# A change to a kernel

A Trainium2 kernel in raw Bass. Each change is traced through the code before it is run; then its result is given, and at the end why.

## The inputs

The reference program's inputs, by name, type and shape:

~~~text
L0_attn_hidden_states: float32 [1, 1024, 512]
L0_attn_W_in: float32 [2048, 512]
L0_attn_conv_w: float32 [1024, 4]
L0_attn_conv_b: float32 [1024]
L0_attn_Wx: float32 [64, 1024]
L0_attn_dt_ln_w: float32 [32]
L0_attn_b_ln_w: float32 [16]
L0_attn_c_ln_w: float32 [16]
L0_attn_Wdt: float32 [1024, 32]
L0_attn_dt_bias: float32 [1024]
L0_attn_A: float32 [1024, 16]
L0_attn_D_param: float32 [1024]
L0_attn_W_out: float32 [512, 1024]
L0_ffn_weight: float32 [512, 512]
L0_ffn_lora_A: float32 [8, 512, 16]
L0_ffn_lora_B: float32 [8, 16, 512]
L0_ffn_gw1: float32 [32, 512]
L0_ffn_gb1: float32 [32]
L0_ffn_ln_gamma: float32 [32]
L0_ffn_ln_beta: float32 [32]
L0_ffn_gw2: float32 [8, 32]
L0_ffn_gb2: float32 [8]
L0_c: float32 [1, 512]
L0_wmod: float32 [512, 3072]
~~~

## The kernel

This version passes the check below. Parts that the changes do not touch are left out, as marked.

~~~python
from contextlib import ExitStack
import concourse.bass as bass
from concourse import mybir
F32 = mybir.dt.float32
U32 = mybir.dt.uint32
ALU = mybir.AluOpType
ACT = mybir.ActivationFunctionType
AX_X = mybir.AxisListType.X
P = 128
T = 1024
H = 512
D = 1024
NS = 16
R = 32
KW = 4
NE, TOPK, ER, GH = 8, 2, 16, 32
# ... lines 17 to 19 left out
TC = 256
CHUNKS = T // TC
TT = TC // P
NT = T // P
KH = H // P
KD = D // P
PAIRS = KD // 2
# ... lines 27 to 29 left out
N_DRIVE, N_DECAY, N_BREP = 3, 2, 2
NB = 2
XW = R + 2 * NS
CW, CB, DP, AC = 0, KD * KW, KD * KW + KD, KD * KW + 2 * KD
DCOLS = AC + NS * KD
R_LN, R_GB1, R_GAM, R_BET, R_GB2 = 0, XW, XW + GH, XW + 2 * GH, XW + 3 * GH
ROWS = R_GB2 + NE
SA, CA, GA, SB, CBM, GB = range(6)
# ... lines 38 to 67 stand in the diff
                rows_d, c_d, w_mod, ident_d, iota_d, out):
    jobs = plan_jobs()
    b_scratch = nc.dram_tensor("b_scratch", (CHUNKS, NS, TC), F32, kind="Internal").ap()
    x2_scratch = nc.dram_tensor("x2_scratch", (T, H), F32, kind="Internal").ap()
    with ExitStack() as ctx:
        def sb(name, shape, dt=F32):
            return ctx.enter_context(nc.sbuf_tensor(name, shape, dt))
        def sem(name):
            return ctx.enter_context(nc.semaphore(name))
        wu = sb("wu", [P, KH, D])
        wg = sb("wg", [P, KH, D])
        wo = sb("wo", [P, KD, H])
        wf = sb("wf", [P, KH, H])
        wla = sb("wla", [P, KH, NE * ER])
        wlb = sb("wlb", [P, H])
        wx = sb("wx", [P, KD, XW])
        wdt = sb("wdt", [R + 1, D])
        wg1 = sb("wg1", [P, KH, GH])
        wg2 = sb("wg2", [GH, NE])
# ... lines 87 to 90 left out
        ones = sb("ones", [P, P])
        ccol = sb("ccol", [P, 3, KH])
        mcol = sb("mcol", [P, 4, KH])
        gar = sb("gar", [P, H])
        gbr = sb("gbr", [P, H])
        big = sb("big", [P, 6, KD * TC])
        wmod = big[:, :, :].rearrange("p a b -> p (a b)").rearrange("p (k n) -> p k n", k=KH)
# ... lines 98 to 104 stand in the diff
        xin = sb("xin", [P, TT, H])
        xn = sb("xn", [P, TT, H])
        hT = [sb(f"hT{i}", [P, KH, TC]) for i in range(2)]
        upre = [sb(f"upre{i}", [P, 2, KW - 1 + TC]) for i in range(2)]
        halo = sb("halo", [P, KD, KW - 1])
        xh = sb("xh", [P, KD, TC])
# ... lines 111 to 113 left out
        ghT = upre[1][0:GH, 1, 0:TC]
# ... lines 115 to 119 left out
        delta = sb("delta", [P, KD, TC])
        du = sb("du", [P, KD, TC])
# ... lines 122 to 125 left out
        mv = sb("mv", [P, TT, 2])
        rstd = sb("rstd", [P, TT, 1])
        mhalf = sb("mhalf", [P, 8])
        xres = sb("xres", [P, TT, H])
# ... lines 130 to 136 stand in the diff
        gh = sb("gh", [P, TT, GH])
        gates = sb("gates", [P, TT, NE])
        lt = sb("lt", [P, NT, NE * ER])
        cbc = lt[:, 0:KH, :]
        topv = sb("topv", [P, NT, 8])
# ... lines 142 to 150 left out
        stT = [ctx.enter_context(nc.psum_tensor(f"stT{i}", [P, KD * P], F32)) for i in range(2)]
        bank_ready = [sem(f"bank_ready{i}") for i in range(SIDE)]
        bank_free = [sem(f"bank_free{i}") for i in range(SIDE)]
        loads = ["c", "consts", "wm0", "wm1", "wm2", "wu", "wx", "wg", "wo", "wf", "small", "lora"]
        loaded = {n: sem(f"ld_{n}") for n in loads}
        n_load = {}
        xin_loaded, xres_loaded = sem("xin_loaded"), sem("xres_loaded")
        x2_stored, x2_back = sem("x2_stored"), sem("x2_back")
        out_stored = [sem(f"out_stored{i}") for i in range(4)]
        b_stored = sem("b_stored")
# ... lines 161 to 167 stand in the diff
        ssT_ready, ms_ready, rinv_ready, ssn_ready = sem("ssT_ready"), sem("ms_ready"), sem("rinv_ready"), sem("ssn_ready")
        bT_ready, dtT_ready = sem("bT_ready"), sem("dtT_ready")
        log_ready, delta_ready, du_ready = sem("log_ready"), sem("delta_ready"), sem("du_ready")
# ... lines 171 to 177 stand in the diff
        ghT_ready = sem("ghT_ready")
        lt_ready, hot_ready, diff_ready, ediff_ready = sem("lt_ready"), sem("hot_ready"), sem("diff_ready"), sem("ediff_ready")
        lw_ready, lwT_ready, fin_ready = sem("lw_ready"), sem("lwT_ready"), sem("fin_ready")
        def psum(name):
            return side[jobs[name][0]]
        def wait_job(eng, name):
            bank, nth = jobs[name]
            eng.wait_ge(bank_ready[bank], nth)
        def free(name):
            return bank_free[jobs[name][0]]
        class Chain:
            def __init__(self, eng, s):
                self.eng, self.s, self.n = eng, s, 0
            def __call__(self, ins):
                self.n += 1
                ins.then_inc(self.s, 1)
                self.eng.wait_ge(self.s, self.n)
        def wait_load(eng, name):
            eng.wait_ge(loaded[name], 16 * n_load[name])
        def xn_front(c):
            return TT * (c + 1 + max(0, c - 2))
        def xn_back(c):
            return TT * (min(c + 3, CHUNKS) + c + 1)
        def slots():
            for c in range(-1, CHUNKS + 1):
# ... lines 203 to 217 stand in the diff
            def load(group, dst, src):
# ... lines 219 to 228 stand in the diff
            load("wu", wu[:], w_in_u)
            load("wx", wx[:], w_x)
# ... lines 231 to 236 stand in the diff
                    sp.dma_start(xin[:], xt[c + 2]).then_inc(xin_loaded, 16)
                if c >= 1 and slot == 0:
                    if c >= 2:
                        sp.wait_ge(x2_stored, 16 * (c - 1))
                    sp.dma_start(xres[:], xt[c - 1]).then_inc(xres_loaded, 16)
                if c + 1 < CHUNKS and slot == 13:
                    sp.wait_ge(bT_ready, c + 2)
                    sp.dma_start(b_scratch[c + 1], bT[R:R + NS, :]).then_inc(b_stored, 16)
                g = c * NS + slot + 2
                if g % NB == 0 and 0 <= g < UNITS:
                    j = g // NB
                    if g % NS == 0:
                        sp.wait_ge(b_stored, 16 * (g // NS + 1))
                    if j >= N_BREP:
                        sp.wait_ge(drive_ready, NB * (j - N_BREP) + NB)
# ... lines 252 to 273 stand in the diff
            for i in range(4):
                sp.wait_ge(out_stored[i], 16 * NT // 4)
        @block.tensor
        def _(pe):
            def begin(name):
                bank, nth = jobs[name]
                if nth > 1:
                    pe.wait_ge(bank_free[bank], nth - 1)
# ... lines 282 to 301 stand in the diff
                    ps = begin(job(j))
                    for k in range(2):
                        for t in range(TT):
                            f = (2 * j + k) * P
                            last = pe.transpose(ps[:, k * TC + t * P:k * TC + (t + 1) * P],
                                                src[:, t, f:f + P], ident[:])
                    end(job(j), last)
            def project_pair(name, weights, q, rhs):
                ps = begin(name)
                for i in range(2):
                    d0 = (2 * q + i) * P
                    for k in range(KH):
                        last = pe.matmul(ps[:, i * TC:(i + 1) * TC], weights[:, k, d0:d0 + P], rhs[:, k, :],
                                         start=(k == 0), stop=(k == KH - 1))
                end(name, last)
            def front(c, stage):
                if stage == "lnT":
                    pe.wait_ge(xn_ready, xn_front(c))
                    turn_tokens(lambda j: f"lnT{j}.{c}", xn)
                if stage[0] == "u":
                    pe.wait_ge(hT_ready, KH * (c + 1))
                    project_pair(f"{stage}.{c}", wu, int(stage[1]), hT[c % 2])
                if stage == "xp":
                    ps = begin(f"xp.{c}")
                    pe.wait_ge(u_ready, 2 * (c + 1))
                    for k in range(KD):
                        last = pe.matmul(ps[0:XW, 0:TC], wx[:, k, :], u[c % 2][:, k, :],
                                         start=(k == 0), stop=(k == KD - 1))
                    end(f"xp.{c}", last)
                if stage == "xpT":
                    ps = begin(f"xpT.{c}")
                    pe.wait_ge(ssT_ready, c + 1)
                    for t in range(TT):
                        last = pe.transpose(ps[:, t * XW:(t + 1) * XW], ssT[:, t * P:(t + 1) * P],
                                            ident[0:XW, 0:XW])
                    end(f"xpT.{c}", last)
                if stage == "dbT":
                    ps = begin(f"dbT.{c}")
                    pe.wait_ge(ssn_ready, c + 1)
                    for t in range(TT):
                        last = pe.transpose(ps[0:R + NS, t * P:(t + 1) * P], ssn[c % 2][:, t, 0:R + NS], ident[:])
                    end(f"dbT.{c}", last)
                if stage == "dt":
                    pe.wait_ge(dtT_ready, c + 1)
                    for q in range(PAIRS):
                        ps = begin(f"dt{q}.{c}")
                        for i in range(2):
                            d0 = (2 * q + i) * P
                            last = pe.matmul(ps[:, i * TC:(i + 1) * TC], wdt[:, d0:d0 + P], dtT[:, :],
                                             start=True, stop=True)
                        end(f"dt{q}.{c}", last)
            def back(c, stage):
                if stage == "y":
                    pe.wait_ge(added, TT * NS * (c + 1))
                    for q in range(PAIRS):
                        ps = begin(f"y{q}.{c}")
                        for i in range(2):
                            for t in range(TT):
                                d0 = (2 * q + i) * P
                                last = pe.transpose(ps[:, i * TC + t * P:i * TC + (t + 1) * P],
                                                    acc[:, t, d0:d0 + P], ident[:])
                        end(f"y{q}.{c}", last)
                if stage in ("g0", "g1", "g2", "g3"):
                    wait_load(pe, "wg")
                    project_pair(f"{stage}.{c}", wg, int(stage[1]), hT[c % 2])
# ... lines 367 to 373 stand in the diff
                                         start=(k == 0), stop=(k == KD - 1))
                    if not first:
                        end(f"o{t}.{c}", last)
                if stage == "l2T":
                    pe.wait_ge(xn_ready, xn_back(c))
                    turn_tokens(lambda j: f"l2T{j}.{c}", xn)
                if stage == "gh":
                    ps = begin(f"gh.{c}")
                    pe.wait_ge(h2T_ready, KH * (c + 1))
                    wait_load(pe, "small")
                    wait_load(pe, "lora")
                    for t in range(TT):
                        for k in range(KH):
                            last = pe.matmul(ps[:, t * GH:(t + 1) * GH], h2T[:, k, t * P:(t + 1) * P],
                                             wg1[:, k, :], start=(k == 0), stop=(k == KH - 1))
                    end(f"gh.{c}", last)
                if stage == "la":
                    ps = begin(f"la.{c}")
                    for t in range(TT):
                        for k in range(KH):
                            last = pe.matmul(ps[:, t * P:(t + 1) * P], h2T[:, k, t * P:(t + 1) * P],
                                             wla[:, k, :], start=(k == 0), stop=(k == KH - 1))
                    end(f"la.{c}", last)
# ... lines 397 to 403 stand in the diff
                    end(f"m{t}.{c}", last)
                if stage == "ghT":
                    ps = begin(f"ghT.{c}")
                    pe.wait_ge(gh_ready, c + 1)
                    for t in range(TT):
                        last = pe.transpose(ps[0:GH, t * P:(t + 1) * P], gh[:, t, :], ident[:])
                    end(f"ghT.{c}", last)
                if stage == "gt":
                    ps = begin(f"gt.{c}")
                    pe.wait_ge(ghT_ready, c + 1)
                    for t in range(TT):
                        last = pe.matmul(ps[:, t * NE:(t + 1) * NE], ghT[:, t * P:(t + 1) * P], wg2[:, :],
                                         start=True, stop=True)
                    end(f"gt.{c}", last)
# ... lines 418 to 434 stand in the diff
                        k = TT * g + t
                        pe.wait_ge(scanned, g + 1)
                        if k >= 2:
                            pe.wait_ge(added, k - 1)
                        for d in range(KD):
                            last = pe.transpose(stT[k % 2][:, d * P:(d + 1) * P],
                                                drive[g % N_DRIVE][:, d, t * P:(t + 1) * P], ident[:])
                        last.then_inc(turned, 1)
            ps = begin("count")
            pe.wait_ge(hot_ready, 1)
            for t in range(NT):
                last = pe.matmul(ps[:, 0:TOPK * NE], ones[:], hot[:, t, :, :].rearrange("p k e -> p (k e)"),
# ... lines 447 to 449 left out
            for j in range(2):
                ps = begin(f"lwT{j}")
                for i in range(NT // 2):
                    last = pe.transpose(ps[:, i * P:(i + 1) * P], lw[:, j * NT // 2 + i, :], ident[:])
                end(f"lwT{j}", last)
            for t in range(NT):
                ps = begin(f"lo{t}")
                pe.wait_ge(lwT_ready, t // (NT // 2) + 1)
                end(f"lo{t}", pe.matmul(ps[:, :], lwT[:, t, :], wlb[:, :], start=True, stop=True))
        @block.scalar
        def _(act):
# ... lines 461 to 470 left out
            def front(c, stage):
# ... lines 472 to 510 left out
                if stage == "dbT":
# ... lines 512 to 515 left out
                    act.activation(dtT[0:R, :], psum(name)[0:R, 0:TC], ACT.Copy).then_inc(dtT_ready, 1)
                    act.activation(bT[R:R + NS, :], psum(name)[R:R + NS, 0:TC], ACT.Copy).then_inc(bT_ready, 1)
                    act.wait_ge(dtT_ready, c + 1)
                    act.wait_ge(bT_ready, c + 1)
                    act.sem_inc(free(name), 1)
                if stage == "log":
                    act.wait_ge(u_ready, 2 * (c + 1))
                    log = xh[:, :, :].rearrange("p d t -> p (d t)")
                    for q in range(PAIRS):
                        wait_job(act, f"dt{q}.{c}")
                        ins = act.activation(log[:, q * 512:(q + 1) * 512], psum(f"dt{q}.{c}")[:, :], ACT.Abs)
                        ins.then_inc(act_chain, 1)
                    act.wait_ge(act_chain, 5 * c + 4)
                    act.activation(log, log, ACT.Exp, scale=-1.0).then_inc(act_chain, 1)
                    act.wait_ge(act_chain, 5 * c + 5)
                    act.activation(log, log, ACT.Ln, bias=1.0).then_inc(log_ready, 1)
                if stage == "first" and c >= 1:
                    act.wait_ge(first_ready, c)
                    act.activation(inj[c % 2][:], inj[c % 2][:], ACT.Exp).then_inc(first_exp, 1)
            def back(c, stage):
# ... lines 536 to 542 stand in the diff
                if stage == "l2T":
                    if c == 0:
                        act.wait_ge(mcol_ready, 2)
                    evacuate_norm.n = KH * c
                    evacuate_norm(lambda j: f"l2T{j}.{c}", h2T, 2, h2T_ready)
                if stage == "la":
                    wait_job(act, f"la.{c}")
                    act.activation(lt[:, TT * c:TT * c + TT, :].rearrange("p t n -> p (t n)"),
                                   psum(f"la.{c}")[:, 0:TT * P], ACT.Copy).then_inc(lt_ready, 1)
                    act.wait_ge(lt_ready, c + 1)
                    act.sem_inc(free(f"la.{c}"), 1)
                if stage == "ghT":
                    wait_job(act, f"ghT.{c}")
                    act.activation(ghT[:, :], psum(f"ghT.{c}")[0:GH, 0:TC], ACT.Copy).then_inc(ghT_ready, 1)
                    act.wait_ge(ghT_ready, c + 1)
# ... lines 558 to 578 stand in the diff
                    if g == 0:
                        act.wait_ge(consts_set, 2)
                    if n == 0:
                        act.wait_ge(delta_ready, PAIRS * (cc + 1))
                    if g >= N_DECAY:
                        act.wait_ge(scanned, g - N_DECAY + 1)
                    for d in range(KD):
                        ins = act.activation(decay[g % N_DECAY][:, d, 1:], delta[:, d, 1:], ACT.Exp,
                                             scale=dcols[:, AC + n * KD + d:AC + n * KD + d + 1])
                    ins.then_inc(decay_ready, 1)
# ... lines 589 to 593 left out
            for j in range(2):
                wait_job(act, f"lwT{j}")
                half = NT // 2
                act.activation(lwT[:, j * half:(j + 1) * half, :].rearrange("p t n -> p (t n)"),
                               psum(f"lwT{j}")[:, :], ACT.Copy).then_inc(lwT_ready, 1)
                act.wait_ge(lwT_ready, j + 1)
                act.sem_inc(free(f"lwT{j}"), 1)
        @block.gpsimd
        def _(pool):
# ... lines 603 to 607 left out
            pool.sem_inc(consts_set, 1)
# ... lines 609 to 612 left out
            def front(c, stage):
                nonlocal n_var
                if stage == "rstd":
                    n_var += 1
                    pool.wait_ge(var_ready, n_var)
                    rsqrt(rstd[:], rstd[:], TT, rstd_ready)
                if stage == "rms":
                    pool.wait_ge(ms_ready, c + 1)
                    rsqrt(rinv[:], rinv[:], 3 * TT, rinv_ready)
            def back(c, stage):
                nonlocal n_var
                if stage == "rstd":
                    n_var += 1
                    pool.wait_ge(var_ready, n_var)
                    rsqrt(rstd[:], rstd[:], TT, rstd_ready)
# ... lines 628 to 637 stand in the diff
                g = c * NS + slot + 2
                if 0 <= g < UNITS:
                    j = g // NB
                    if g == 0:
# ... lines 642 to 644 left out
                        pool.sem_inc(consts_set, 1)
                    if g % NS == 0:
                        pool.wait_ge(du_ready, g // NS + 1)
# ... lines 648 to 652 left out
                    pool.tensor_tensor(drive[g % N_DRIVE], du[:],
                                       brep[j % N_BREP][:, g % NB:g % NB + 1, :].broadcast_to([P, KD, TC]),
                                       ALU.mult).then_inc(drive_ready, 1)
                stages(POOL_STAGES, c, slot, front, back)
        @block.vector
        def _(dve):
# ... lines 659 to 675 left out
            def front(c, stage):
# ... lines 677 to 736 left out
                if stage == "delta":
# ... lines 738 to 740 left out
                    for q in range(PAIRS):
                        ins = dve.scalar_tensor_tensor(
# ... lines 743 to 746 left out
                        ins.then_inc(delta_ready, 1)
                    for q in range(PAIRS):
                        dve.wait_ge(delta_ready, PAIRS * c + q + 1)
                        dve.sem_inc(free(f"dt{q}.{c}"), 1)
                    if c >= 1:
                        dve.tensor_tensor(inj[c % 2][:], dcols[:, AC:AC + NS * KD].rearrange("p (n d) -> p n d", n=NS),
                                          delta[:, :, 0:1].rearrange("p d o -> p o d").broadcast_to([P, NS, KD]),
                                          ALU.mult).then_inc(first_ready, 1)
            def back(c, stage):
                uc = u[c % 2]
                if stage == "skip":
                    for q in range(PAIRS):
                        wait_job(dve, f"y{q}.{c}")
                        for i in range(2):
                            d = 2 * q + i
                            ins = dve.scalar_tensor_tensor(
                                out=uc[:, d, :], in0=uc[:, d, :], scalar=dcols[:, DP + d:DP + d + 1],
                                in1=psum(f"y{q}.{c}")[:, i * TC:(i + 1) * TC], op0=ALU.mult, op1=ALU.add)
                            if i == 0:
# ... lines 766 to 772 stand in the diff
                        chain(dve.scalar_tensor_tensor(out=g2, in0=g2, scalar=1.0, in1=psum(f"g{q}.{c}")[:, :],
                                                       op0=ALU.add, op1=ALU.mult))
                        dve.sem_inc(free(f"g{q}.{c}"), 1)
                        z = uc[:, 2 * q:2 * q + 2, :].rearrange("p i t -> p (i t)")
                        dve.scalar_tensor_tensor(out=z, in0=g2, scalar=0.5, in1=z,
                                                 op0=ALU.mult, op1=ALU.mult).then_inc(z_ready, 1)
                if stage in ("o0", "o1"):
                    t = int(stage[1])
                    name = f"o{t}.{c}"
# ... lines 782 to 790 stand in the diff
                    for j in range(2):
                        wait_job(dve, f"lnT{j}.{c + 2}" if c + 2 < CHUNKS else f"l2T{j}.{c - 1}")
                    normalise(xres)
                if stage == "gate1":
                    name = f"gh.{c}"
# ... lines 796 to 798 left out
                    dve.sem_inc(free(name), 1)
                    for t in range(TT):
                        ins = dve.bn_stats(stat2[:, t, :], gh[:, t, :])
                    chain(ins)
                    for t in range(TT):
                        ins = dve.bn_aggr(mv2[:, t, :], stat2[:, t, :])
                    chain(ins)
                    dve.tensor_scalar(rstd2[:], mv2[:, :, 1:2], LN_EPS, None, ALU.add).then_inc(gvar_ready, 1)
                if stage == "gate2":
                    dve.wait_ge(grstd_ready, c + 1)
                    for t in range(TT):
                        ins = dve.tensor_scalar(gh[:, t, :], gh[:, t, :], mv2[:, t, 0:1], rstd2[:, t, :],
                                                ALU.subtract, ALU.mult)
                    chain(ins)
                    chain(dve.tensor_tensor(gh[:], gh[:], rows[:, None, R_GAM:R_GAM + GH].broadcast_to([P, TT, GH]),
                                            ALU.mult))
                    chain(dve.tensor_tensor(gh[:], gh[:], rows[:, None, R_BET:R_BET + GH].broadcast_to([P, TT, GH]),
                                            ALU.add))
                    dve.tensor_scalar(gh[:], gh[:], 0.0, None, ALU.max).then_inc(gh_ready, 1)
                if stage in ("m0", "m1"):
# ... lines 819 to 829 stand in the diff
                    chain(dve.tensor_tensor(gates[:], rows[:, None, R_GB2:R_GB2 + NE].broadcast_to([P, TT, NE]),
                                            psum(name)[:, 0:TT * NE].rearrange("p (t n) -> p t n", t=TT), ALU.add))
                    dve.sem_inc(free(name), 1)
                    for t in range(TT):
                        ins = dve.max(topv[:, TT * c + t, :], gates[:, t, :])
                    chain(ins)
                    for t in range(TT):
                        ins = dve.max_index(topi[:, TT * c + t, :], topv[:, TT * c + t, :], gates[:, t, :])
# ... lines 838 to 843 left out
            def scan(g):
                dve.wait_ge(decay_ready, g + 1)
                dve.wait_ge(drive_ready, g + 1)
# ... lines 847 to 851 left out
                dve.tensor_tensor_scan(flat, decay[g % N_DECAY].rearrange("p d t -> p (d t)"), flat, 0.0,
                                       ALU.mult, ALU.add).then_inc(scanned, 1)
            def add_states(g):
                c, n = g // NS, g % NS
                for t in range(TT):
# ... lines 857 to 859 left out
                    if n == 0:
                        if t == 0 and c >= 1:
                            for q in range(PAIRS):
                                wait_job(dve, f"y{q}.{c - 1}")
                        dve.tensor_scalar(acc[:, t, :], stT[k % 2][:], cn, None, ALU.mult).then_inc(added, 1)
                    else:
# ... lines 866 to 881 stand in the diff
                chain(dve.tensor_scalar(mcol[:, i + 1, :], psum(name)[:, KH:2 * KH], 1.0, None, ALU.add))
                dve.sem_inc(free(name), 1)
                dve.sem_inc(mcol_ready, 1)
            wait_load(dve, "c")
            chain(dve.tensor_scalar(ccol[:, 2, :], ccol[:, 0, :], 0.5, None, ALU.mult))
            dve.wait_ge(c_tanh, 1)
            chain(dve.scalar_tensor_tensor(out=ccol[:, 2, :], in0=ccol[:, 1, :], scalar=1.0, in1=ccol[:, 2, :],
                                           op0=ALU.add, op1=ALU.mult))
            dve.tensor_copy(cbc, ccol[:, 2, :].rearrange("p (k o) -> p k o", o=1).broadcast_to([P, KH, P])
                            ).then_inc(c_ready, 1)
            wait_load(dve, "consts")
# ... lines 893 to 899 stand in the diff
                    if slot == 0 and g < UNITS:
                        keep_last(g - 1)
                        dve.wait_ge(carried, NS * c)
                        dve.wait_ge(first_exp, c)
# ... lines 904 to 914 stand in the diff
                    add_states(g - 1)
            chain(dve.tensor_copy(idx[:], topi[:, :, 0:TOPK]))
            dve.tensor_tensor(hot[:].rearrange("p t k e -> p (t k) e"),
                              idx[:].rearrange("p t (k o) -> p (t k) o", o=1).broadcast_to([P, NT * TOPK, NE]),
                              iota[:, None, :].broadcast_to([P, NT * TOPK, NE]), ALU.is_equal).then_inc(hot_ready, 1)
# ... lines 920 to 932 left out
            dve.sem_inc(free("count"), 1)
# ... lines 934 to 937 left out
            chain(dve.tensor_tensor(wexp, hotw[:, :, 0, :], hotw[:, :, 1, :], ALU.add))
            dve.wait_ge(lt_ready, CHUNKS)
            dve.scalar_tensor_tensor(
                out=lw.rearrange("p t (e r) -> p (t e) r", e=NE),
# ... lines 942 to 956 stand in the diff
    from concourse.bass_utils import run_bass_kernel_spmd
    a = {k: np.asarray(v) for k, v in inputs.items()}
    def tiles(m):
        return np.ascontiguousarray(m.reshape(-1, P, m.shape[1]).transpose(1, 0, 2))
# ... lines 961 to 967 left out
        "w_in_g": tiles(w_in[:, D:]),
# ... lines 969 to 972 left out
        "w_out": tiles(a["L0_attn_W_out"].T),
        "w_ffn": tiles(a["L0_ffn_weight"].T),
        "lora_a": tiles(a["L0_ffn_lora_A"].transpose(1, 0, 2).reshape(H, NE * ER)),
        "lora_b": a["L0_ffn_lora_B"].reshape(NE * ER, H),
        "gw1": tiles(a["L0_ffn_gw1"].T),
# ... lines 978 to 981 left out
        "w_mod": tiles(a["L0_wmod"]),
# ... lines 983 to 995 left out
~~~

## The check

Each version is built for the chip and then run in the instruction-level simulator with its race detector on. The run must end, and the outputs must be finite and agree with the reference within bounds. A version can fail by a data race, a semaphore race, a deadlock, NaN or inf, wrong values, a read of memory that it has not written, or a refusal by the build. The simulator fills memory that was never written with NaN and refuses most reads of bytes that still belong to an earlier tile.

## Change 1, to the kernel above

~~~diff
--- before.py
+++ after.py
@@ -38,30 +38,40 @@
 TENSOR_STAGES = {
     1: ["b:y", "b:g0"], 2: ["b:g1", "b:g2"], 3: ["b:g3", "f:lnT"], 4: ["f:u0", "f:u1"], 5: ["f:u2", "b:oa0"],
     6: ["f:u3", "b:ob0"], 7: ["b:oa1", "b:ob1"], 9: ["f:xp"], 10: ["f:xpT", "b:l2T"], 11: ["b:gh", "b:m0"],
-    12: ["b:m1"], 13: ["f:dbT", "f:dt"], 14: ["b:la", "b:ghT"], 15: ["b:gt"]}
+    12: ["f:dbT", "b:m1"], 13: ["f:dt"], 14: ["b:la", "b:ghT"], 15: ["b:gt"],
+    (CHUNKS, 11): ["b:gh", "b:la"], (CHUNKS, 12): ["b:ghT"], (CHUNKS, 13): ["b:gt"], (CHUNKS, 14): ["b:m0", "b:m1"],
+    (CHUNKS, 15): []}
 SCALAR_STAGES = {
     2: ["b:g0"], 3: ["b:g1", "b:g2", "f:lnT"], 4: ["b:g3", "f:u0", "f:u1"], 5: ["f:u2"], 6: ["f:u3"],
-    8: ["f:tanh"], 9: ["f:xp"], 10: ["b:l2T"], 13: ["f:dbT", "f:log"], 14: ["b:la", "b:ghT"], 15: ["f:first"]}
+    8: ["f:tanh"], 9: ["f:xp"], 10: ["b:l2T"], 12: ["f:dbT"], 13: ["f:log"], 14: ["b:la", "b:ghT"], 15: ["f:first"]}
 VECTOR_STAGES = {
     0: ["f:stats"], 1: ["f:norm", "b:skip"], 2: ["b:z0"], 3: ["b:z1", "b:z2"], 4: ["b:z3"],
     5: ["f:conv0", "f:conv1"], 6: ["f:conv2"], 7: ["f:conv3", "b:o0"], 8: ["b:o1", "b:stats", "f:silu"],
-    9: ["b:norm"], 11: ["f:rms", "b:gate1"], 12: ["f:rmsn", "b:m0"], 13: ["b:gate2", "b:m1"],
-    14: ["f:delta"], 15: ["b:top"]}
-POOL_STAGES = {0: ["f:rstd"], 8: ["b:rstd"], 11: ["f:rms"], 12: ["b:rgate"]}
-SCALAR_STAGES_FIRST = (13,)
+    9: ["b:norm"], 10: ["f:rms"], 11: ["f:rmsn", "b:gate1"], 12: ["b:m0"], 13: ["b:gate2", "b:m1"],
+    14: ["f:delta"], 15: ["b:top"],
+    (CHUNKS, 12): ["b:gate2"], (CHUNKS, 13): ["b:top"], (CHUNKS, 15): []}
+POOL_STAGES = {0: ["f:rstd"], 8: ["b:rstd"], 10: ["f:rms"], 11: ["b:rgate"]}
+SCALAR_STAGES_FIRST = (2, 3, 4, 12, 13)
 JOBS_OF = {"y": ["y0", "y1", "y2", "y3"], "lnT": ["lnT0", "lnT1"], "l2T": ["l2T0", "l2T1"], "oa0": ["o0"], "ob0": [],
            "oa1": ["o1"], "ob1": [], "dt": ["dt0", "dt1", "dt2", "dt3"]}
+SETUP_JOBS = {3: ["modA"], 10: ["modga", "modB"], 11: ["modgb"]}
+EARLY = {"u0": "g0", "u1": "g1", "u2": "g2", "u3": "g3", "conv0": "e0", "conv1": "e1", "conv2": "e2", "conv3": "e3"}
+def chunk_stages(table, c, slot):
+    for stage in table.get((CHUNKS, slot) if c == CHUNKS and (CHUNKS, slot) in table else slot, []):
+        part, stage = stage.split(":")
+        if part == "f" and c + 1 < CHUNKS:
+            yield c + 1, stage
+        if part == "f" and c + 1 == CHUNKS and stage in EARLY:
+            yield c, EARLY[stage]
+        if part == "b" and c >= 1 and not (c == CHUNKS and stage in ("g0", "g1", "g2", "g3")):
+            yield c - 1, stage
 def plan_jobs():
-    names = ["mod0", "mod1", "modA"]
+    names = []
     for c in range(-1, CHUNKS + 1):
         for slot in range(SLOTS):
-            for stage in TENSOR_STAGES.get(slot, []):
-                part, stage = stage.split(":")
-                of = c + 1 if part == "f" else c - 1
-                if 0 <= of < CHUNKS:
-                    names += [f"{j}.{of}" for j in JOBS_OF.get(stage, [stage])]
-            if c == -1 and slot == 8:
-                names += ["mod2", "mod3", "mod4", "mod5", "modB"]
+            names += SETUP_JOBS.get(slot, []) if c == -1 else []
+            for of, stage in chunk_stages(TENSOR_STAGES, c, slot):
+                names += [f"{j}.{of}" for j in JOBS_OF.get(stage, [stage])]
     names += ["count"] + [f"lwT{j}" for j in range(2)] + [f"lo{t}" for t in range(NT)]
     return {n: (i % SIDE, i // SIDE + 1) for i, n in enumerate(names)}
 def adaln_block(nc, x, w_in_u, w_in_g, dcols_d, w_x, w_dt, w_out, w_ffn, lora_a, lora_b, gw1, gw2,
@@ -98,7 +108,7 @@
         drive = [big[:, i, :].rearrange("p (d t) -> p d t", d=KD) for i in range(N_DRIVE)]
         acc = big[:, 3, :].rearrange("p (t d) -> p t d", t=TT)
         decay = [big[:, 4 + i, :].rearrange("p (d t) -> p d t", d=KD) for i in range(N_DECAY)]
-        x2r = big[:, 0:2, :].rearrange("p a b -> p (a b)").rearrange("p (t h) -> p t h", t=NT)
+        x2r = big[:, 0:2, :].rearrange("p a b -> p (a b)").rearrange("p (t h) -> p t h", t=NT)[:, 0:NT - TT, :]
         lwT = big[:, 4, 0:NT * P].rearrange("p (t n) -> p t n", t=NT)
         lw = big[:, 5, 0:NT * P].rearrange("p (t n) -> p t n", t=NT)
         fin = big[:, 3, :].rearrange("p (b h) -> p b h", h=H)
@@ -130,7 +140,6 @@
         gth = [sb(f"gth{i}", [P, 2, TC]) for i in range(2)]
         h2T = sb("h2T", [P, KH, TC])
         tmp = gth[0][:].rearrange("p i t -> p (i t)")
-        mrow = xres[0:1, :, :]
         stat2 = sb("stat2", [P, TT, 6])
         mv2 = sb("mv2", [P, TT, 2])
         rstd2 = sb("rstd2", [P, TT, 1])
@@ -161,7 +170,7 @@
         brep_loaded = [sem(f"brep_loaded{i}") for i in range(N_BREP)]
         dve_chain, pool_chain, act_chain = sem("dve_chain"), sem("pool_chain"), sem("act_chain")
         consts_set, c_tanh, c_ready = sem("consts_set"), sem("c_tanh"), sem("c_ready")
-        mrow_ready, mcol_ready = sem("mrow_ready"), sem("mcol_ready")
+        mcol_ready, gates_ready, scaled = sem("mcol_ready"), sem("gates_ready"), sem("scaled")
         var_ready, rstd_ready, xn_ready, xin_used = sem("var_ready"), sem("rstd_ready"), sem("xn_ready"), sem("xin_used")
         hT_ready, taps_ready, conv_done, halo_saved = sem("hT_ready"), sem("taps_ready"), sem("conv_done"), sem("halo_saved")
         tanh_ready, u_ready = sem("tanh_ready"), sem("u_ready")
@@ -171,7 +180,7 @@
         first_ready, first_exp = sem("first_ready"), sem("first_exp")
         decay_ready, drive_ready, scanned = sem("decay_ready"), sem("drive_ready"), sem("scanned")
         turned, added, carried, acc_read = sem("turned"), sem("added"), sem("carried"), sem("acc_read")
-        gth_ready, z_ready = sem("gth_ready"), sem("z_ready")
+        gth_ready, z_ready, early_ready = sem("gth_ready"), sem("z_ready"), sem("early_ready")
         x2_ready = sem("x2_ready")
         h2T_ready, x2m_ready = sem("h2T_ready"), sem("x2m_ready")
         gvar_ready, grstd_ready, gh_ready = sem("gvar_ready"), sem("grstd_ready"), sem("gh_ready")
@@ -203,15 +212,11 @@
                 for slot in range(SLOTS):
                     yield c, slot
         def stages(table, c, slot, front, back):
-            for stage in table.get(slot, []):
-                part, stage = stage.split(":")
-                if part == "f" and c + 1 < CHUNKS:
-                    front(c + 1, stage)
-                if part == "b" and c >= 1:
-                    back(c - 1, stage)
+            for of, stage in chunk_stages(table, c, slot):
+                (front if of == c + 1 else back)(of, stage)
         def wait_mod_done(eng):
-            for r in range(2, 6):
-                wait_job(eng, f"mod{r}")
+            for name in ("modA", "modga", "modB", "modgb"):
+                wait_job(eng, name)
         block = ctx.enter_context(nc.Block())
         @block.sync
         def _(sp):
@@ -219,10 +224,10 @@
                 n_load[group] = n_load.get(group, 0) + 1
                 sp.dma_start(dst, src).then_inc(loaded[group], 16)
             load("c", ccol[:, 0, :], c_d)
-            load("wm0", wmod[:, :, 0:1024], w_mod[:, :, 0:1024])
             xt = x.rearrange("(c t p) h -> c p t h", p=P, t=TT)
             sp.dma_start(xin[:], xt[0]).then_inc(xin_loaded, 16)
             load("consts", ident[:], ident_d)
+            load("wm0", wmod[:, :, 0:1024], w_mod[:, :, 0:1024])
             load("consts", iota[:], iota_d)
             load("consts", dcols[:], dcols_d)
             load("consts", rows[:], rows_d.broadcast_to([P, ROWS]))
@@ -231,6 +236,13 @@
             load("wx", wdt[:], w_dt)
             load("wm1", wmod[:, :, 1024:2048], w_mod[:, :, 1024:2048])
             load("wm2", wmod[:, :, 2048:3072], w_mod[:, :, 2048:3072])
+            load("wo", wo[:], w_out)
+            load("wf", wf[:], w_ffn)
+            load("lora", wla[:], lora_a)
+            load("lora", wlb[:], lora_b)
+            load("small", wg1[:], gw1)
+            load("small", wg2[:], gw2)
+            load("wg", wg[:], w_in_g)
             for c, slot in slots():
                 if c + 2 < CHUNKS and slot == 4:
                     sp.wait_ge(xin_used, c + 2)
@@ -252,22 +264,15 @@
                     cc, n = g // NS, g % NS
                     src = b_scratch[cc:cc + 1, n:n + NB, :].broadcast_to([P, NB, TC])
                     sp.dma_start(brep[j % N_BREP][:], src).then_inc(brep_loaded[j % N_BREP], 16)
-                if c == -1 and slot == 15:
-                    load("wg", wg[:], w_in_g)
-                    load("wo", wo[:], w_out)
-                    load("wf", wf[:], w_ffn)
-                    load("small", wg1[:], gw1)
-                    load("small", wg2[:], gw2)
-                    load("lora", wla[:], lora_a)
-                    load("lora", wlb[:], lora_b)
-                if c >= 1 and slot == 14:
+                if 1 <= c < CHUNKS and slot == 14:
                     sp.wait_ge(x2m_ready, TT * c)
                     sp.dma_start(x2_scratch.rearrange("(c t p) h -> c p t h", p=P, t=TT)[c - 1],
                                  xres[:]).then_inc(x2_stored, 16)
-            sp.wait_ge(x2_stored, 16 * CHUNKS)
+            sp.wait_ge(x2_stored, 16 * (CHUNKS - 1))
             sp.wait_ge(turned, TT * UNITS)
             sp.wait_ge(carried, UNITS - NS)
-            sp.dma_start(x2r[:], x2_scratch.rearrange("(t p) h -> p t h", p=P)).then_inc(x2_back, 16)
+            sp.dma_start(x2r, x2_scratch[0:(NT - TT) * P, :].rearrange("(t p) h -> p t h", p=P)
+                         ).then_inc(x2_back, 16)
             for t in range(NT):
                 sp.wait_ge(fin_ready, t + 1)
                 sp.dma_start(out[t * P:(t + 1) * P, :], fin[:, t % 4, :]).then_inc(out_stored[t % 4], 16)
@@ -282,20 +287,22 @@
                 return side[bank]
             def end(name, ins):
                 ins.then_inc(bank_ready[jobs[name][0]], 1)
-            def mod_row(r):
-                ps = begin(f"mod{r}")
+            def mod_row(name, r):
+                ps = begin(name)
                 wait_load(pe, f"wm{r // 2}")
                 for k in range(KH):
                     last = pe.matmul(ps[:, :], cbc[:, k, :], wmod[:, k, r * H:(r + 1) * H],
                                      start=(k == 0), stop=(k == KH - 1))
-                end(f"mod{r}", last)
-            def mod_cols(name, n_rows):
+                end(name, last)
+            def mod_cols(name, rows_):
                 ps = begin(name)
-                pe.wait_ge(mrow_ready, n_rows)
-                for i in range(2):
-                    for k in range(KH):
-                        last = pe.matmul(ps[:, i * KH + k:i * KH + k + 1], mrow[0:1, i, k * P:(k + 1) * P],
-                                         ones[0:1, 0:1], start=True, stop=True)
+                for i, r in enumerate(rows_):
+                    wait_load(pe, f"wm{r // 2}")
+                    for m in range(KH):
+                        for k in range(KH):
+                            f = r * H + m * P
+                            last = pe.matmul(ps[:, i * KH + m:i * KH + m + 1], wmod[:, k, f:f + P],
+                                             ccol[:, 2, k:k + 1], start=(k == 0), stop=(k == KH - 1))
                 end(name, last)
             def turn_tokens(job, src):
                 for j in range(2):
@@ -367,7 +374,7 @@
                 if stage[0] == "o":
                     t, first = int(stage[2]), stage[1] == "a"
                     ps = begin(f"o{t}.{c}") if first else psum(f"o{t}.{c}")
-                    wait_load(pe, "wo")
+                    pe.wait_ge(scaled, 3)
                     pe.wait_ge(z_ready, PAIRS * (c + 1))
                     for k in range(KD)[:KD // 2] if first else range(KD)[KD // 2:]:
                         last = pe.matmul(ps[:, :], u[c % 2][:, k, t * P:(t + 1) * P], wo[:, k, :],
@@ -397,7 +404,6 @@
                 if stage in ("m0", "m1"):
                     t = int(stage[1])
                     ps = begin(f"m{t}.{c}")
-                    wait_load(pe, "wf")
                     for k in range(KH):
                         last = pe.matmul(ps[:, :], h2T[:, k, t * P:(t + 1) * P], wf[:, k, :],
                                          start=(k == 0), stop=(k == KH - 1))
@@ -418,17 +424,19 @@
             pe.wait_ge(consts_set, 1)
             wait_load(pe, "consts")
             pe.wait_ge(c_ready, 1)
-            mod_row(SA)
-            mod_row(CA)
-            mod_cols("modA", 2)
-            wait_load(pe, "wu")
-            wait_load(pe, "wx")
             for c, slot in slots():
+                if c == -1 and slot == 3:
+                    mod_cols("modA", (SA, CA))
+                if c == -1 and slot == 4:
+                    wait_load(pe, "wu")
+                if c == -1 and slot == 9:
+                    wait_load(pe, "wx")
+                if c == -1 and slot == 10:
+                    mod_row("modga", GA)
+                    mod_cols("modB", (SB, CBM))
+                if c == -1 and slot == 11:
+                    mod_row("modgb", GB)
                 stages(TENSOR_STAGES, c, slot, front, back)
-                if c == -1 and slot == 8:
-                    for r in (GA, SB, CBM, GB):
-                        mod_row(r)
-                    mod_cols("modB", 4)
                 if 0 <= c < CHUNKS:
                     g = c * NS + slot
                     for t in range(TT):
@@ -536,7 +544,9 @@
                 if stage in ("g0", "g1", "g2", "g3"):
                     q = int(stage[1])
                     wait_job(act, f"g{q}.{c}")
-                    if 4 * c + q >= 2:
+                    if c == CHUNKS - 1:
+                        act.wait_ge(*((early_ready, q - 1) if q >= 2 else (z_ready, 4 * c)))
+                    elif 4 * c + q >= 2:
                         act.wait_ge(z_ready, 4 * c + q - 1)
                     act.activation(gth[q % 2][:].rearrange("p i t -> p (i t)"), psum(f"g{q}.{c}")[:, :],
                                    ACT.Tanh, scale=0.5).then_inc(gth_ready, 1)
@@ -558,21 +568,9 @@
                     act.sem_inc(free(f"ghT.{c}"), 1)
             wait_load(act, "c")
             act.activation(ccol[:, 1, :], ccol[:, 0, :], ACT.Tanh, scale=0.5).then_inc(c_tanh, 1)
-            def mod_row_out(r, i, n):
-                wait_job(act, f"mod{r}")
-                act.activation(mrow[0:1, i, :], psum(f"mod{r}")[0:1, :], ACT.Copy,
-                               ).then_inc(mrow_ready, 1)
-                act.wait_ge(mrow_ready, n)
-                act.sem_inc(free(f"mod{r}"), 1)
-            mod_row_out(SA, 0, 1)
-            mod_row_out(CA, 1, 2)
             for c, slot in slots():
                 if slot in SCALAR_STAGES_FIRST:
                     stages(SCALAR_STAGES, c, slot, front, back)
-                if c == -1 and slot == 8:
-                    act.wait_ge(mcol_ready, 1)
-                    mod_row_out(SB, 0, 3)
-                    mod_row_out(CBM, 1, 4)
                 g = c * NS + slot + 2
                 if 0 <= g < UNITS:
                     cc, n = g // NS, g % NS
@@ -628,10 +626,15 @@
                 if stage == "rgate":
                     pool.wait_ge(gvar_ready, c + 1)
                     rsqrt(rstd2[:], rstd2[:], TT, grstd_ready)
+            for gate, n, names, w in ((gar, 1, ("wo",), wo[:]), (gbr, 2, ("wf",), wf[:]), (gbr, 2, ("lora",), wlb[:, None, :])):
+                pool.wait_ge(gates_ready, n)
+                for name in names:
+                    wait_load(pool, name)
+                k = w.shape[1]
+                pool.tensor_tensor(w, w, gate[:, None, :].broadcast_to([P, k, H]), ALU.mult).then_inc(scaled, 1)
             for c, slot in slots():
-                if c + 1 < CHUNKS and slot == 14:
-                    if c >= 0:
-                        pool.wait_ge(drive_ready, NS * (c + 1))
+                if 0 <= c < CHUNKS - 1 and slot == 14:
+                    pool.wait_ge(drive_ready, NS * (c + 1))
                     pool.wait_ge(delta_ready, PAIRS * (c + 2))
                     pool.wait_ge(u_ready, 2 * (c + 2))
                     pool.tensor_tensor(du[:], delta[:], u[(c + 1) % 2][:], ALU.mult).then_inc(du_ready, 1)
@@ -766,7 +769,21 @@
                                 continue
                         chain(ins)
                         dve.sem_inc(free(f"y{q}.{c}"), 1)
-                if stage[0] == "z":
+                if stage[0] == "e":
+                    q = int(stage[1])
+                    dve.wait_ge(gth_ready, 4 * c + q + 1)
+                    chain(dve.scalar_tensor_tensor(
+                        out=xh[:, 2 * q:2 * q + 2, :].rearrange("p i t -> p (i t)"),
+                        in0=gth[q % 2][:].rearrange("p i t -> p (i t)"), scalar=1.0, in1=psum(f"g{q}.{c}")[:, :],
+                        op0=ALU.add, op1=ALU.mult))
+                    dve.sem_inc(early_ready, 1)
+                    dve.sem_inc(free(f"g{q}.{c}"), 1)
+                if stage[0] == "z" and c == CHUNKS - 1:
+                    q = int(stage[1])
+                    pair = lambda a: a[:, 2 * q:2 * q + 2, :].rearrange("p i t -> p (i t)")
+                    dve.scalar_tensor_tensor(out=pair(uc), in0=pair(xh), scalar=0.5, in1=pair(uc),
+                                             op0=ALU.mult, op1=ALU.mult).then_inc(z_ready, 1)
+                elif stage[0] == "z":
                     for q in (int(stage[1]),):
                         dve.wait_ge(gth_ready, 4 * c + q + 1)
                         g2 = gth[q % 2][:].rearrange("p i t -> p (i t)")
@@ -782,9 +799,8 @@
                     wait_job(dve, name)
                     if t == 0:
                         dve.wait_ge(xres_loaded, 16 * (c + 1))
-                    chain(dve.tensor_tensor(tmp, gar[:], psum(name)[:, :], ALU.mult))
+                    chain(dve.tensor_tensor(xres[:, t, :], xres[:, t, :], psum(name)[:, :], ALU.add))
                     dve.sem_inc(free(name), 1)
-                    chain(dve.tensor_tensor(xres[:, t, :], xres[:, t, :], tmp, ALU.add))
                 if stage == "stats":
                     norm_stats(xres)
                 if stage == "norm":
@@ -819,11 +835,9 @@
                     t = int(stage[1])
                     name = f"m{t}.{c}"
                     wait_job(dve, name)
-                    if t > 0:
-                        dve.wait_ge(x2m_ready, TT * c + t)
-                    chain(dve.tensor_tensor(tmp, gbr[:], psum(name)[:, :], ALU.mult))
+                    chain(dve.tensor_tensor(xres[:, t, :], xres[:, t, :], psum(name)[:, :], ALU.add))
+                    dve.sem_inc(x2m_ready, 1)
                     dve.sem_inc(free(name), 1)
-                    dve.tensor_tensor(xres[:, t, :], xres[:, t, :], tmp, ALU.add).then_inc(x2m_ready, 1)
                 if stage == "top":
                     name = f"gt.{c}"
                     wait_job(dve, name)
@@ -866,16 +880,17 @@
                         dve.wait_ge(added, k - 1)
                         dve.scalar_tensor_tensor(out=acc[:, t, :], in0=stT[k % 2][:], scalar=cn, in1=acc[:, t, :],
                                                  op0=ALU.mult, op1=ALU.add).then_inc(added, 1)
-            def gate_row(r, dst):
-                wait_job(dve, f"mod{r}")
-                ps = psum(f"mod{r}")
+            def gate_row(name, dst):
+                wait_job(dve, name)
+                ps = psum(name)
                 chain(dve.tensor_scalar(dst[:], ps[:, :], 0.0, 2.0, ALU.is_ge, ALU.mult))
                 chain(dve.tensor_scalar(dst[:], dst[:], -1.0, None, ALU.add))
                 chain(dve.tensor_scalar(tmp, ps[:, :], -1.0, None, ALU.mult))
                 chain(dve.scalar_tensor_tensor(out=tmp, in0=ps[:, :], scalar=0.25, in1=tmp,
                                                op0=ALU.max, op1=ALU.max))
-                dve.sem_inc(free(f"mod{r}"), 1)
+                dve.sem_inc(free(name), 1)
                 chain(dve.tensor_tensor(dst[:], dst[:], tmp, ALU.mult))
+                dve.sem_inc(gates_ready, 1)
             def mod_cols(name, i, n_ready):
                 wait_job(dve, name)
                 chain(dve.tensor_copy(mcol[:, i, :], psum(name)[:, 0:KH]))
@@ -893,7 +908,6 @@
             dve.tensor_scalar(dcols[:, CW:DP], dcols[:, CW:DP], 0.5, None, ALU.mult).then_inc(c_ready, 1)
             dve.wait_ge(c_ready, 2)
             dve.wait_ge(consts_set, 1)
-            mod_cols("modA", 0, 1)
             for c, slot in slots():
                 g = c * NS + slot
                 if 0 < g <= UNITS:
@@ -904,11 +918,19 @@
                         chain(dve.tensor_tensor(inj[c % 2][:], inj[c % 2][:], carry[:], ALU.mult))
                 if 0 <= g < UNITS:
                     scan(g)
+                if c == -1 and slot == 3:
+                    mod_cols("modA", 0, 1)
                 stages(VECTOR_STAGES, c, slot, front, back)
-                if c == -1 and slot == 8:
-                    gate_row(GA, gar)
-                    gate_row(GB, gbr)
+                if c == -1 and slot == 11:
+                    gate_row("modga", gar)
                     mod_cols("modB", 2, 2)
+                    gate_row("modgb", gbr)
+                if c == -1 and slot == 14:
+                    for q in range(PAIRS):
+                        s = slice(2 * q, 2 * q + 2)
+                        dve.wait_ge(delta_ready, q + 1)
+                        ins = dve.tensor_tensor(du[:, s, :], delta[:, s, :], u[0][:, s, :], ALU.mult)
+                    ins.then_inc(du_ready, 1)
                 if 0 < g <= UNITS:
                     if not (slot == 0 and g < UNITS):
                         keep_last(g - 1)
@@ -942,15 +964,18 @@
                 in0=lt[:].rearrange("p t (e r) -> p (t e) r", e=NE), scalar=ALPHA,
                 in1=wexp.rearrange("p t (e o) -> p (t e) o", o=1).broadcast_to([P, NT * NE, ER]),
                 op0=ALU.mult, op1=ALU.mult).then_inc(lw_ready, 1)
+            back(CHUNKS - 1, "m0")
+            back(CHUNKS - 1, "m1")
             dve.wait_ge(x2_back, 16)
             for t in range(NT):
                 name = f"lo{t}"
                 wait_job(dve, name)
                 if t >= 4:
                     dve.wait_ge(out_stored[t % 4], 16 * (t // 4))
-                chain(dve.tensor_tensor(fin[:, t % 4, :], gbr[:], psum(name)[:, :], ALU.mult))
+                x2 = x2r[:, t, :] if t < NT - TT else xres[:, t - (NT - TT), :]
+                chain(dve.tensor_tensor(fin[:, t % 4, :], x2, psum(name)[:, :], ALU.add))
+                dve.sem_inc(fin_ready, 1)
                 dve.sem_inc(free(name), 1)
-                dve.tensor_tensor(fin[:, t % 4, :], fin[:, t % 4, :], x2r[:, t, :], ALU.add).then_inc(fin_ready, 1)
 def kernel(**inputs):
     import numpy as np
     import concourse.bacc as bacc
~~~

### Trace

1. Hunks in order.
- Stage tables: dbT moves to slot 12; rms, rmsn and rgate move a slot earlier; (CHUNKS, slot) overrides appear; `EARLY` replaces the front u and conv stages at c = 3; `SETUP_JOBS` plans modA, modga, modB, modgb; side PSUM banks are re-dealt.
- `x2r` shrinks to NT-TT tiles; `mrow` is removed.
- Semaphores: `mrow_ready` goes; `gates_ready`, `scaled`, `early_ready` arrive.
- Sync: the weight loads move ahead of the slot loop, wm0 moves, and the last chunk's x2 is no longer stored.
- Tensor: `mod_cols` multiplies `wmod` by `ccol[:, 2, k:k+1]` directly; mod jobs move into slots 3, 10 and 11; o waits on `scaled` 3; m loses its wf wait.
- Scalar: the early g wait is added; `mod_row_out` is removed.
- Pool: a scaling loop over wo, wf and wlb is inserted before the slot loop; the first du leaves Pool.
- Vector: e stages, a new z for chunk 3, shorter o and m, `gates_ready` increments, modA at slot 3, the gates at slot 11, the first du at slot 14, the last m0 and m1 after the loop, a shorter final add.

2. Tables and job plan. `plan_jobs` and the PE both walk `chunk_stages`. At c=-1 the setup names come before the stages in a slot, and the PE calls `mod_cols("modA", ...)`, then `modga`, `modB`, `modgb` before `stages`. Slot 3 gives modA then lnT0.0 and lnT1.0; slot 10 gives modga, modB, xpT.0; slot 11 gives modgb. Plan order and issue order agree, so the bank ordinals hold.

3. `mod_cols` on the PE. For i=0, m=0 the four matmuls k=0..3 write one column, start at k=0 and stop at k=3; m=1 begins only afterwards. Each start clears the bank's bits, but a finished column receives no further add, so nothing is lost. That matches the PSUM page of the Trainium skill, by which `first_mm` clears bits and leaves data. Operands are `[P, 128]` and `[P, 1]`, both fp32 in SBUF. `ccol[:, 2, :]` is finished by a chained DVE instruction before the `cbc` copy that increments `c_ready`, and the PE has `pe.wait_ge(c_ready, 1)`. The DVE's second `c_ready` increment, on dcols, is issued after the chain too, so either increment follows the `ccol` write.

4. The Pool insertion. Quoted, at the body level of the Pool function, ahead of its slot loop:
`for gate, n, names, w in ((gar, 1, ("wo",), wo[:]), ...): pool.wait_ge(gates_ready, n)`
then `for c, slot in slots():`.
The question is who brings `gates_ready` to 1, and whether that needs Pool. The only increment is at the end of `gate_row`, `dve.sem_inc(gates_ready, 1)`, called under `if c == -1 and slot == 11` on the DVE, after that slot's `stages(VECTOR_STAGES, ...)`. So the DVE must first pass all stages of c=-1, slots 0 to 11.

5. The DVE by hand at c=-1. g = -16 + slot is negative, so no scan runs. Slot 0: `f:stats` for chunk 0. Slot 1: `f:norm` for chunk 0, which needs `rstd`. Slots 5 to 7: convs. Slot 8: silu. Slot 10: `f:rms`. Slot 11: `f:rmsn`, needing `rinv`, and only then `gate_row("modga", gar)`.
Pool by hand: slot 0 of c=-1 holds `f:rstd`, through `front(0, "rstd")`, with `pool.wait_ge(var_ready, n_var)` and `rsqrt(rstd[:], rstd[:], TT, rstd_ready)`. Slot 10 holds `f:rms`, with `rsqrt(rinv[:], rinv[:], 3 * TT, rinv_ready)`. Both are calls inside the slot loop, after the inserted waits. Pool's sequencer stands at `gates_ready >= 1` and issues neither.

6. Could something break that cycle? The DVE's own waits on `rstd_ready` and `rinv_ready` lie in lines left out (659 to 675 and 677 to 736). Those semaphores are passed to `rsqrt` as its completion signal, and the parallel printed consumer, gate2, has `dve.wait_ge(grstd_ready, c + 1)`. Normalising needs the inverse root written in place over `rstd`, so the consumer has to wait on it. An earlier Pool call of chunk 0's rstd would have to sit in lines 603 to 612, before `front` is defined, while `f:rstd` is still scheduled for chunk 0 in the table with `n_var` counted up there. No printed line supplies one. The other side closes as well: the PE's slot 3 lnT has `pe.wait_ge(xn_ready, xn_front(0))`, with xn_front(0) = 2*(0+1+0) = 2, fed by norm, so the PE stops in slot 3 and never issues modga in slot 10. The DVE's `wait_job(dve, "modga")` could not be met either. The chain is Pool -> `gates_ready` -> DVE slot 11 -> norm in slot 1 -> `rstd_ready` -> Pool.

7. Before the change Pool met the slot loop directly and ran `f:rstd` first, so the insertion alone creates the cycle. It depends on no timing: every engine takes its queue in program order, and the waits stand in the program.

8. Remaining places. `scaled`: three Pool increments on one semaphore, consumed by `pe.wait_ge(scaled, 3)`, which only all three can reach, so m and lo, later on the PE, are covered for wf and wlb. wlb as `[:, None, :]` is `[P,1,H]` and gbr broadcast matches it.

9. EARLY at c=3. u0 becomes `back(3, "g0")` because 3 is not c+1. The scalar wait for q=0 is `z_ready` 12, the count after chunks 0 to 2; for q=2 it is `early_ready` 1, given after e0 has read gth[0] through `chain`. `gth_ready` reaches 13 to 16 in order. The e stages write xh, whose last user, chunk 3's log, ran at c=2. At c=4 the g stages are skipped and z reads xh, written by chained instructions. These close.

10. The first du at slot 14: `delta` is produced by the DVE in that slot's stage, `delta_ready` reaches 1..4, and the loop waits for q+1 each time; u[0] is ready by slot 8. `du_ready` rises by one on the last instruction; the earlier three sit in the same in-order engine ahead of it. Pool's later du for c >= 0 keeps its counts.

11. The tail. At c=4 m0 and m1 are issued on the PE in slot 14 and drained after lw; `x2_stored` is awaited to 16*3, matching three stores for c=1..3; x2r has six tiles, and t=6,7 read xres, which `back(3, "m0")` and `back(3, "m1")` update with `chain`. SIDE is left out, so bank reuse there cannot be counted.

12. Weighing. The Pool wait on `gates_ready` stands ahead of the reciprocal roots on which the DVE waits before it reaches the gate computation; this is certain on every schedule and is met in the first slots of c=-1, before any output or late value. No other fault was found. The forecast is that the run stops early, with Pool, DVE and PE waiting on one another.

Verdict before the run: it deadlocks (chance of passing: 4 in 100).

### Result

The version deadlocked.

~~~text
DeadlockException: Deadlock detected!
simulate(): machine quiescent with 23 timeline(s) still parked — deadlock:
  Core 0: DVE waits for PL, PL waits for DVE.
  Core 0: DVE is stuck at I-3808 (TensorScalarPtr, kernel.py:676): rstd_ready (Sem141) is 0 and must be >= 1. PL I-3493 (Tensor
~~~

## Trying a fix

Steps 4 to 6 name it: DVE's `rstd_ready` 0, needing 1, is step 5's missing Pool root; PL's line is cut, likely at `gates_ready`. The scaling loop must follow Pool's slot-10 `rms`; slot 12 also follows DVE's slot-11 gates and precedes every `drive`.

~~~diff
--- before.py
+++ after.py
@@ -627,11 +627,12 @@
                     pool.wait_ge(gvar_ready, c + 1)
                     rsqrt(rstd2[:], rstd2[:], TT, grstd_ready)
-            for gate, n, names, w in ((gar, 1, ("wo",), wo[:]), (gbr, 2, ("wf",), wf[:]), (gbr, 2, ("lora",), wlb[:, None, :])):
-                pool.wait_ge(gates_ready, n)
-                for name in names:
-                    wait_load(pool, name)
-                k = w.shape[1]
-                pool.tensor_tensor(w, w, gate[:, None, :].broadcast_to([P, k, H]), ALU.mult).then_inc(scaled, 1)
             for c, slot in slots():
+                if c == -1 and slot == 12:
+                    for gate, n, names, w in ((gar, 1, ("wo",), wo[:]), (gbr, 2, ("wf",), wf[:]), (gbr, 2, ("lora",), wlb[:, None, :])):
+                        pool.wait_ge(gates_ready, n)
+                        for name in names:
+                            wait_load(pool, name)
+                        k = w.shape[1]
+                        pool.tensor_tensor(w, w, gate[:, None, :].broadcast_to([P, k, H]), ALU.mult).then_inc(scaled, 1)
                 if 0 <= c < CHUNKS - 1 and slot == 14:
                     pool.wait_ge(drive_ready, NS * (c + 1))
~~~

Pool now issues chunk 0's `rstd` and `rms` before it waits on `gates_ready`, so DVE can reach slot 11 and raise it to 2. The three `scaled` increments still precede PE's first wait for 3, at c=1. No count or space total changes. The first run stopped before the early gates and the tail, so a second fault there, or a bank-reuse cycle resting on the left-out `SIDE`, is the remaining risk. Chance of passing: 80 in 100.

The patched version passed the check.

The run confirms that no deadlock is left under this check and that the early gates and the tail, which the first run did not reach, pass with it; no hunk is proven alone, and the patched version was not run on a chip. The patch cures the fault. It gives up no part of the change: the first `drive` still queues behind the scaling, and no other printed place needs mending. What Pool was parked on was read as likely.

## Why change 1 failed

The deciding rule comes from the code: a wait must not precede, on its own queue, work that the awaited increment needs. Before the change Pool entered its slot loop with no wait on the gates, so its roots came first. A chip would hang too (not run): the hang guide in the Trainium skill lists an unsatisfiable set of semaphore waits as a cause.

The trace in hindsight. The forecast was right. Step 4 decided it by placing `pool.wait_ge(gates_ready, n)` before the slot loop and finding its only increment at DVE slot 11; step 5 closed the ring through `f:rstd` in slot 0.

Step 6 rested on left-out lines for the DVE's `rstd_ready` wait and for the absence of an earlier Pool root. The message settles both: the DVE waits there, and the count is still 0.

Step 9 ends the use of `xh` too early: the log stage's `Ln` raises `log_ready` for a later reader, most likely the DVE's delta stage in slot 14 of c=2, whose operands are left out. The e stages come after that stage on the same engine, behind its own waits on `delta_ready`, so the conclusion of step 9 on `xh` is not changed.

Step 11 left bank reuse open because `SIDE` is not printed. The failing run did not reach the tail; the patched version ran through it and passed, so no bank cycle showed there.

To carry over. When a wait is inserted into an engine's program, follow the awaited increment back through its producer's program order and the waits found there, and check that nothing on that path needs an instruction which the waiting engine issues only after the inserted wait.
